# A change to a kernel

A Trainium2 kernel in Tile for eight cores. Each change is traced through the code before it is run; then its result is given, and at the end why.

## The inputs

From the reference program:

~~~python
kernel_name = 'mk_adj_preln_d4_adj_r2_e67ba2'
~~~

The reference program's inputs, by name, type and shape, before any split over the cores:

~~~text
x: bfloat16 [4096, 128]
adj: bfloat16 [4096, 4096]
L0_gnn_W1: bfloat16 [128, 256]
L0_gnn_b1: bfloat16 [256]
L0_gnn_W2: bfloat16 [256, 128]
L0_gnn_b2: bfloat16 [128]
L1_gnn_beta: bfloat16 [1]
L2_gnn_W: bfloat16 [2, 128, 64]
L2_gnn_a_self: bfloat16 [2, 64]
L2_gnn_a_neigh: bfloat16 [2, 64]
L2_gnn_bias: bfloat16 [128]
L3_gnn_W: bfloat16 [4, 128, 128]
L3_gnn_a_src: bfloat16 [4, 128]
L3_gnn_a_tgt: bfloat16 [4, 128]
~~~

## The kernel

This version passes the check below. Parts that the changes do not touch are left out, as marked.

~~~python
from contextlib import ExitStack
from concourse import mybir
import concourse.bass as bass
import concourse.kernels.custom_comms.mesh as mesh
F32 = mybir.dt.float32
BF = mybir.dt.bfloat16
F16 = mybir.dt.float16
A = mybir.AluOpType
AF = mybir.ActivationFunctionType
X = mybir.AxisListType.X
ET = mybir.EngineType
G = [list(range(8))]
STAGE = 4
THETA0 = 4.8828122e-4
NEG = 1e9
# ... lines 16 to 18 left out
def kernel(tc, ins, outs):
    nc = tc.nc
    V, S, T, P = nc.vector, nc.scalar, nc.tensor, nc.gpsimd
    def gather(out, in_):
        mesh.tile_mesh_allgather_device(tc, out, in_, "R p f -> S p R f", replica_groups=G)
    class Fill:
        def __init__(self):
            self.q = []
        def __call__(self, n=1):
            for _ in range(min(n, len(self.q))):
# ... lines 29 to 35 stand in the diff
        lp = l0.enter_context(tc.sbuf_pool(name="l0", bufs=1))
        R0, R1, R2, R3, R4 = [big.tile([128, 16384], BF, name="R%d" % i) for i in range(5)]
        S.preload_act_table_set("natural_log_exp_and_others")
        xb = R2[:, 512:1024].rearrange("p (b d) -> p b d", b=4)
        nc.sync.dma_start(out=xb, in_=ins["x"].rearrange("(p b) d -> p b d", b=4))
        adjn = R0[:].rearrange("p (r b j) -> p r b j", r=8, b=4)
        adjd = ins["adj"].rearrange("(p b) j -> p b j", b=4)
        def load(eng, r):
            eng.dma_start(out=adjn[:, r], in_=adjd[:, :, r * 512:(r + 1) * 512])
        for r in range(5):
            load(nc.sync, r)
        W1 = lp.tile([128, 256], F32, name="W1")
        W2 = lp.tile([128, 2, 128], F32, name="W2")
        W1b = R2[:, 0:256]
        W2b = R2[:, 256:512].rearrange("p (k d) -> p k d", k=2)
        b1 = lp.tile([128, 2], F32, name="b1")
        b2 = lp.tile([1, 128], F32, name="b2")
        beta = sb.tile([128, 1], F32, name="beta")
        bias2 = sb.tile([128, 128], F32, name="bias2")
        Wc2 = sb.tile([128, 2, 64], BF, name="Wc2")
        av2 = sb.tile([128, 2, 2, 64], BF, name="av2")
        W3 = sb.tile([128, 4, 128], BF, name="W3")
        av3 = sb.tile([128, 2, 4, 128], BF, name="av3")
        idf = sb.tile([128, 128], F32, name="idf")
        P.memset(idf[:], 0.0)
        P.affine_select(out=idf[:], in_=idf[:], compare_op=A.not_equal, fill=1.0, base=0,
                        pattern=[[-1, 128]], channel_multiplier=1)
        P.dma_start(out=b1[:], in_=ins["L0_gnn_b1"].rearrange("(k f) -> f k", k=2))
        P.dma_start(out=b2[:], in_=ins["L0_gnn_b2"].rearrange("(o d) -> o d", o=1))
        P.dma_start(out=beta[:], in_=ins["L1_gnn_beta"][:].partition_broadcast(128))
        P.dma_start(out=bias2[:], in_=ins["L2_gnn_bias"][:].partition_broadcast(128))
        ones1 = sb.tile([128, 128], F32, name="ones1")
        V.memset(ones1[:], 1.0)
        epsln = sb.tile([128, 1], F32, name="epsln")
        V.memset(epsln[:], 1e-5)
        epsn = sb.tile([128, 1], F32, name="epsn")
        V.memset(epsn[:], 1e-7)
        idb = sb.tile([128, 128], BF, name="idb")
        id9 = sb.tile([128, 128], BF, name="id9")
        SEL = sb.tile([128, 512], BF, name="SEL")
        SPL = sb.tile([128, 4, 32], BF, name="SPL")
        RB = sb.tile([128, 2, 4, 32], BF, name="RB")
        RC = sb.tile([128, 2, 4, 32], BF, name="RC")
        wa2 = sb.tile([128, 4], F32, name="wa2")
        wa3 = sb.tile([128, 8], F32, name="wa3")
        junk = sb.tile([128, 128], F32, name="junk")
        junka = sb.tile([128, 128], F32, name="junka")
        Xr = sb.tile([128, 4, 128], F32, name="Xr")
        Q = sb.tile([128, 4, 128], F32, name="Q")
        rs = sb.tile([128, 4], F32, name="rs")
        def weights_dot(out, w, a):
            V.tensor_tensor_reduce(out=junk[:, 0:w.shape[-1]], in0=w, in1=a, scale=1.0, scalar=0.0,
                                   op0=A.mult, op1=A.add, accum_out=out)
        def small(name, shape=(128, 4)):
            return wk.tile(list(shape), F32, name=name)
        def dot4(out, in0, in1):
            for b in range(4):
                V.tensor_tensor_reduce(out=junk[:], in0=in0(b), in1=in1(b), scale=1.0, scalar=0.0,
                                       op0=A.mult, op1=A.add, accum_out=out[:, b:b + 1])
        def stats(src):
# ... lines 96 to 100 left out
            S.activation(out=lv[:], in_=mv[:, :, 1], func=AF.Ln, bias=epsln[:])
            S.activation(out=rs[:], in_=lv[:], func=AF.Exp, scale=-0.5)
            for b in range(4):
                V.tensor_scalar(out=Q[:, b, :], in0=src[:, b, :], scalar1=mv[:, b, 0:1], scalar2=0.0,
                                op0=A.subtract, op1=A.max)
        def sumsq_q(lo):
            ss = small("ssq")
            for b in range(2):
                S.activation(out=junka[:, lo:], in_=Q[:, b + 2, lo:], func=AF.Square, accum_out=ss[:, b + 2:b + 3])
            for b in range(2):
                V.tensor_tensor_reduce(out=junk[:, lo:], in0=Q[:, b, lo:], in1=Q[:, b, lo:], scale=1.0, scalar=0.0,
                                       op0=A.mult, op1=A.add, accum_out=ss[:, b:b + 1])
            return ss
        def split3(dst, src, shape):
            r = wk.tile(shape, F32, name="sp%d" % shape[1])
            V.tensor_copy(out=dst[0], in_=src)
            V.tensor_tensor(out=r[:], in0=src, in1=dst[0], op=A.subtract)
            V.tensor_copy(out=dst[1], in_=r[:])
# ... lines 119 to 129 stand in the diff
        EA = R2[:].rearrange("p (b r c q) -> p b r c q", b=4, r=8, c=4)
        mt = R4[:, 0:2048].rearrange("p (b j) -> p b j", b=4)
        amax = sb.tile([128, 4], BF, name="amax")
        T0 = sb.tile([128, 4], F32, name="T0")
# ... lines 134 to 138 left out
        def transposes(r):
            for c2 in (2 * r, 2 * r + 1):
                pt = pt0.tile([128, 2, 512], BF, name="pt")
                for k in range(2):
                    bj = (c2 * 2 + k) % 4
                    for b in range(4):
                        T.transpose(pt[:, k, b * 128:(b + 1) * 128],
                                    adjn[:, r, b, bj::4], idb[:])
                (S.copy if c2 % 2 == 0 or r < 2 else V.tensor_copy)(out=adjT[:, c2 * 2:c2 * 2 + 2, :], in_=pt[:])
        def rowmax(r):
            if r == 1:
                V.tensor_tensor(out=mt[:], in0=adjn[:, 0], in1=adjn[:, 1], op=A.max)
            elif r > 1:
                V.tensor_tensor(out=mt[:], in0=mt[:], in1=adjn[:, r], op=A.max)
        for t in (SPL, RB, RC, SEL):
            V.memset(t[:], 0.0)
        for g in range(4):
            V.memset(SEL[32 * g:32 * g + 3, :], 1.0)
        V.memset(SPL[:, :, 6:12], 1.0)
        stats(xb)
        ss = sumsq_q(1)
        V.tensor_copy(out=idb[:], in_=idf[:])
        r2_ = small("r2_")
        tt(r2_, rs, rs, A.mult)
        ss0, gL, LL = small("ss0"), small("gL"), small("LL")
        tt(ss0, ss, r2_, A.mult)
        g1 = log_gain(ss0, "g1")
        tt(gL, g1, rs, A.mult)
        Lf = lp.tile([128, 4, 128], F32, name="Lf")
        L16 = lp.tile([128, 512], F16, name="L16")
        V.memset(Q[:, :, 0:1], 0.0)
        for b in range(2):
            V.tensor_scalar(out=L16[:, b * 128:(b + 1) * 128], in0=Q[:, b, :], scalar1=gL[:, b:b + 1], scalar2=None,
# ... lines 172 to 189 stand in the diff
                for b in range(4):
                    T.matmul(y(b), lhsT=adjT[:, c, b * 128:(b + 1) * 128], rhs=Lall[:, r, bj * 128:(bj + 1) * 128],
                             start=(c == 0 and b % 2 == 0), stop=(c == 31 and b % 2 == 1), skip_group_check=True)
        transposes(0)
        V.tensor_scalar(out=id9[:], in0=idf[:], scalar1=NEG, scalar2=None, op0=A.mult)
        for b in range(4):
            V.tensor_scalar(out=Lf[:, b, :], in0=Q[:, b, :], scalar1=gL[:, b:b + 1], scalar2=None, op0=A.mult)
        tt(LL, g1, g1, A.mult)
        tt(LL, LL, ss0, A.mult)
        V.tensor_copy(out=Xr[:], in_=xb)
        for r in range(1, 5):
            transposes(r)
            rowmax(r)
        for r in range(5, 8):
# ... lines 204 to 211 stand in the diff
        arow = sb.tile([128, 512], BF, name="arow")
# ... lines 213 to 235 stand in the diff
                T.matmul(ap_[:, b * 128:(b + 1) * 128], lhsT=amax[:, b:b + 1].to_broadcast([128, 128]), rhs=idb[:],
                         start=True, stop=True)
            V.tensor_copy(out=arow[:], in_=ap_[:])
        wps = ps2.tile([128, 512], F32, name="wps")
        def warm(n, wps=wps):
            for _ in range(n):
                T.matmul(wps[:], lhsT=idb[:], rhs=SEL[:], start=True, stop=True)
        def misc():
            V.tensor_scalar(out=T0[:], in0=amax[:], scalar1=-1.0, scalar2=1.0, op0=A.mult, op1=A.add)
            V.tensor_scalar(out=T0[:], in0=T0[:], scalar1=-1e9, scalar2=None, op0=A.mult)
            for h in range(2):
                V.memset(RB[:, h, :, 3 * h:3 * h + 3], 1.0)
                split3([RB[:, h, :, 9 + k] for k in range(3)], T0[:], [128, 4])
        def dots(k):
            for h in range(2):
# ... lines 251 to 264 stand in the diff
        tt(ss3, ss3, YL, A.add)
        tt(ss3, ss3, g2, A.mult)
        tt(ss3, ss3, LL, A.add)
        V.tensor_scalar(out=ss3[:], in0=ss3[:], scalar1=1e-14, scalar2=None, op0=A.max)
        l3, rn3, n3, ep, em, f3 = [small(k) for k in ("l3", "rn3", "n3", "ep", "em", "f3")]
        S.activation(out=l3[:], in_=ss3[:], func=AF.Ln)
        S.activation(out=n3[:], in_=l3[:], func=AF.Exp, scale=0.5)
        S.activation(out=ep[:], in_=n3[:], func=AF.Exp)
        S.activation(out=em[:], in_=n3[:], func=AF.Exp, scale=-1.0)
        S.activation(out=rn3[:], in_=l3[:], func=AF.Exp, scale=-0.5)
        fa(2)
        Y = lp.tile([128, 4, 128], F32, name="Y")
        for b in range(4):
            V.scalar_tensor_tensor(out=Y[:, b, :], in0=y(b), scalar=g2[:, b:b + 1], in1=Lf[:, b, :],
                                   op0=A.mult, op1=A.add)
        tt(f3, ep, em, A.subtract)
        V.scalar_tensor_tensor(out=f3[:], in0=f3[:], scalar=0.5, in1=rn3[:], op0=A.mult, op1=A.mult)
        tt(ep, ep, em, A.add)
        for b in range(4):
            V.tensor_scalar(out=Y[:, b, :], in0=Y[:, b, :], scalar1=f3[:, b:b + 1], scalar2=None, op0=A.mult)
        V.tensor_scalar(out=Y[:, :, 0], in0=ep[:], scalar1=0.5, scalar2=None, op0=A.mult)
        fT = lp.tile([128, 512], F32, name="fT")
# ... lines 287 to 303 stand in the diff
                         skip_group_check=True)
            for k in range(2):
# ... lines 306 to 312 stand in the diff
        def finish():
            ob = sb.tile([128, 512], BF, name="ob")
            oall = gp.tile([128, 8, 512], BF, name="oall", tag="ga")
            V.tensor_copy(out=ob[:], in_=Xr[:].rearrange("p b d -> p (b d)"))
            gather(oall[:], ob[:])
            ov = outs[0].rearrange("(r p b) d -> p r (b d)", r=8, b=4)
            nc.sync.dma_start(out=ov[:, 0:4], in_=oall[:, 0:4])
# ... lines 320 to 325 stand in the diff
        l1 = ctx(ExitStack())
        lp = l1.enter_context(tc.sbuf_pool(name="l1", bufs=1))
# ... lines 328 to 334 stand in the diff
        S.activation(out=rnn[:], in_=ssn[:], func=AF.Ln, bias=epsn[:])
        S.activation(out=rnn[:], in_=rnn[:], func=AF.Exp, scale=-0.5)
        fa(1)
        h1 = lp.tile([128, 4, 130], BF, name="h1")
        V.memset(h1[:, :, 128:130], 1.0)
        tt(rnn, rnn, rs, A.mult)
        xh = lp.tile([128, 4, 128], BF, name="xh")
        for b in range(4):
            V.tensor_scalar(out=xh[:, b, :], in0=Q[:, b, :], scalar1=rnn[:, b:b + 1], scalar2=None, op0=A.mult)
        for b in range(4):
            V.tensor_scalar(out=h1[:, b, 0:128], in0=Q[:, b, :], scalar1=rs[:, b:b + 1], scalar2=None, op0=A.mult)
        xT = lp.tile([128, 512], BF, name="xT")
# ... lines 347 to 356 stand in the diff
        gather(h1a[:], h1[:].rearrange("p b d -> p (b d)"))
        h1v = h1a[:].rearrange("p r (c d) -> p r c d", c=4)
        for _ in range(20):
            fv(1)
            fa(1)
        fa(99)
        PT = R4[:].rearrange("p (c i) -> p c i", i=512)
        rec = small("rec")
        with tc.psum_pool(name="pc", bufs=3) as pc, tc.psum_pool(name="po", bufs=1) as po:
            o1 = [po.tile([128, 2, 130], F32, name="o1%d" % k) for k in range(2)]
            def cosine(c2):
# ... lines 368 to 377 stand in the diff
                    r, bj = divmod(c, 4)
                    for b in range(4):
                        T.matmul(o1[b // 2][:, b % 2, 0:129], lhsT=PT[:, c, b * 128:(b + 1) * 128],
                                 rhs=h1v[:, r, bj, 0:129],
                                 start=(c == 0 and b % 2 == 0), stop=(c == 31 and b % 2 == 1), skip_group_check=True)
# ... lines 383 to 385 left out
            for c2 in range(16):
                mix(c2)
                if c2 + 3 < 16:
                    cosine(c2 + 3)
            for k in range(2):
                V.reciprocal(out=rec[:, 2 * k:2 * k + 2], in_=o1[k][:, :, 128])
            for b in range(4):
                V.scalar_tensor_tensor(out=Xr[:, b, :], in0=o1[b // 2][:, b % 2, 0:128], scalar=rec[:, b:b + 1],
                                       in1=Xr[:, b, :], op0=A.mult, op1=A.add)
# ... lines 395 to 397 left out
        l2 = ctx(ExitStack())
        lp = l2.enter_context(tc.sbuf_pool(name="l2", bufs=1))
        stats(Xr)
        HH = lp.tile([128, 4, 2, 66], BF, name="HH")
        LP = R4[:, 8192:9216].rearrange("p (r f) -> p r f", r=8)
# ... lines 403 to 406 left out
        nf = lp.tile([128, 32, 2], F32, name="nf")
        m2, mu, r2 = [lp.tile([128, 2, 4], F32, name=k) for k in ("m2", "mu", "r2")]
        o2 = lp.tile([128, 4, 128], F32, name="o2")
        sn = lp.tile([128, 4, 4], F32, name="sn")
        hT = lp.tile([128, 512], F32, name="hT", tag="u")
# ... lines 412 to 421 stand in the diff
            V.tensor_tensor(out=sn[:], in0=snp[:], in1=rs[:].unsqueeze(2).to_broadcast([128, 4, 4]), op=A.mult)
            nv = SPL[:, :, 0:6].rearrange("p b (h k) -> p b h k", k=3)
            split3([nv[:, :, :, k] for k in range(3)], sn[:, :, 2:4], [128, 4, 2])
            gather(SPLa[:], SPL[:].rearrange("p b k -> p (b k)"))
            hhp = ps4.tile([128, 4, 2, 64], F32, name="hhp")
            for b in range(4):
                T.matmul(hhp[:, b], lhsT=hTb[:, b * 128:(b + 1) * 128], rhs=Wc2[:], start=True, stop=True)
# ... lines 429 to 434 stand in the diff
        av = SPLa[:].rearrange("p r (c k) -> p (r c) k", c=4)[:, :, 0:6].rearrange("p c (h k) -> p c h k", k=3)
        M = R3[:].rearrange("p (c i) -> p c i", i=512)
        with tc.psum_pool(name="pt4", bufs=1) as pt4, tc.psum_pool(name="pz", bufs=3) as pz, \
                tc.psum_pool(name="po2", bufs=1) as po2:
            lpp = pt4.tile([128, 8, 128], BF, name="lpp", tag="tp")
# ... lines 440 to 466 stand in the diff
                    V.tensor_tensor(out=M[:, 0:w], in0=M[:, 0:w], in1=M[:, w:2 * w], op=A.max)
            def row_side():
# ... lines 469 to 474 stand in the diff
                        T.transpose(rbp[:, h, b * 128:(b + 1) * 128], RB4[:, h * 4 + b].rearrange("p g k -> p (g k)"), idb[:])
                S.copy(out=RAB[:], in_=rbp[:])
            def max_tail(h):
                mp = pt4.tile([128, 4, 128], BF, name="mp", tag="tp")
                for b in range(4):
# ... lines 480 to 487 stand in the diff
                rcp = pt4.tile([128, 512], BF, name="rcp", tag="tp")
# ... lines 489 to 509 stand in the diff
                    for b in range(4):
                        T.matmul(oo[:, b, 0:65], lhsT=PT[:, c % 16, b * 128:(b + 1) * 128], rhs=HHv[:, r, q, h, 0:65],
# ... lines 512 to 546 stand in the diff
        lp = ctx(tc.sbuf_pool(name="l3", bufs=1))
        EAn = R2[:].rearrange("p (b j) -> p b j", b=4)
        Fn = [R0[:, 0:8192], R0[:, 8192:16384], R3[:, 0:8192]]
        Fn = [f.rearrange("p (b j) -> p b j", b=4) for f in Fn]
        FT = [R1[:, 0:8192], R1[:, 8192:16384], R4[:, 0:8192], R4[:, 8192:16384]]
        FT = [f.rearrange("p (c i) -> p c i", i=512) for f in FT]
        h3a = R3[:, 8192:12288].rearrange("p (r f) -> p r f", r=8)
# ... lines 554 to 560 stand in the diff
        agl = lp.tile([128, 16], F32, name="agl")
        agh = lp.tile([128, 8, 16], F32, name="agh")
        Ag = lp.tile([128, 4], F32, name="Ag")
        wA, u2, cn = [lp.tile([128, 4, 4], F32, name=k) for k in ("wA", "u2", "cn")]
        cnb = lp.tile([128, 4, 4], BF, name="cnb")
        cbb = lp.tile([128, 4, 512], BF, name="cbb")
        crows = {}
        def crow_gather(h):
            crows[h] = gp.tile([128, 8, 512], BF, name="crow", tag="ga")
# ... lines 570 to 575 stand in the diff
            for b in range(4):
                S.activation(out=h3b[:, b * 128:(b + 1) * 128], in_=Q[:, b, :], func=AF.Copy, scale=rs[:, b:b + 1])
            anp = ps5.tile([128, 4, 8], F32, name="anp")
            for b in range(4):
                T.matmul(anp[:, b, :], lhsT=hT3[:, b * 128:(b + 1) * 128], rhs=wa3[:], start=True, stop=True)
            V.tensor_tensor(out=an[:], in0=anp[:], in1=rs[:].unsqueeze(2).to_broadcast([128, 4, 8]), op=A.mult)
            atp = ps5.tile([32, 128], F32, name="atp")
            T.transpose(atp[:], an[:].rearrange("p b h -> p (b h)"), idf[:])
            V.tensor_reduce(out=am[:], in_=atp[:], axis=X, op=A.max)
            V.tensor_scalar(out=ad[:], in0=idf[0:32, 0:32], scalar1=am[:], scalar2=None, op0=A.mult)
            agp = ps5.tile([128, 4, 8], F32, name="agp")
            T.matmul(agp[:].rearrange("p b h -> p (b h)"), lhsT=ones1[0:32, :], rhs=ad[:], start=True, stop=True)
# ... lines 588 to 590 left out
            V.tensor_tensor(out=cn[:], in0=an[:, :, 4:8], in1=Ag[:].unsqueeze(1).to_broadcast([128, 4, 4]), op=A.add)
            V.tensor_scalar(out=cn[:], in0=cn[:], scalar1=0.0, scalar2=None, op0=A.max)
            S.activation(out=cnb[:], in_=cn[:], func=AF.Exp, scale=-0.8)
            V.tensor_tensor(out=wA[:], in0=an[:, :, 0:4], in1=Ag[:].unsqueeze(1).to_broadcast([128, 4, 4]), op=A.subtract)
            S.activation(out=u2[:], in_=wA[:], func=AF.Exp, scale=0.2)
            S.activation(out=wA[:], in_=wA[:], func=AF.Exp, scale=0.8)
            for h in range(4):
                bp = ps5.tile([128, 512], F32, name="bp", tag="bp", bufs=2)
                for b in range(4):
                    T.matmul(bp[:, b * 128:(b + 1) * 128], lhsT=cnb[:, b, h:h + 1].to_broadcast([128, 128]), rhs=idb[:],
                             start=True, stop=True)
                (V.tensor_copy if h == 0 else S.copy)(out=cbb[:, h, :], in_=bp[:])
                if h < 2:
# ... lines 604 to 623 stand in the diff
                T.transpose(fp[:, b * 128:(b + 1) * 128], Fn[s % 3][:, b, c * 128:(c + 1) * 128], idb[:])
            return fp
        def unload(s, c, fp, dve):
            out, ac = FT[s % 4][:, c, :], dl[:, s, c:c + 1]
            if dve:
                V.tensor_scalar(out=out, in0=fp[:], scalar1=1.0, scalar2=0.0, op0=A.mult, op1=A.add, accum_out=ac)
            else:
                S.activation(out=out, in_=fp[:], func=AF.Copy, accum_out=ac)
# ... lines 632 to 635 left out
        def den_recv(s):
            V.tensor_reduce(out=rd[:, s, :], in_=das[s][:].rearrange("p r c -> p c r"), axis=X, op=A.add)
            V.reciprocal(out=rd[:, s, :], in_=rd[:, s, :])
        def scale_pool(s):
            c0 = (s % 2) * 16
            P.tensor_tensor(out=Gt[s % 2][:], in0=h3v[:, c0:c0 + 16, :],
                            in1=rd[:, s, :].unsqueeze(2).to_broadcast([128, 16, 128]), op=A.mult)
# ... lines 643 to 647 left out
        def sum_u(s, c):
            if s % 2 == 0 and c == 0:
                ups[s // 2] = pu.tile([128, 512], F32, name="up", tag="up", bufs=2)
            T.matmul(ups[s // 2][:], lhsT=Gt[s % 2][:, c, :], rhs=FT[s % 4][:, c, :],
                     start=(s % 2 == 0 and c == 0), stop=(s % 2 == 1 and c == 15))
        def vals_a(h):
# ... lines 654 to 680 stand in the diff
        for s in range(8):
            hv = s // 2 - 2 if s % 2 == 0 and s >= 4 else None
            if s % 2 == 1 and s < 5:
                crow_gather(s // 2 + 2)
            if hv is not None:
                vals_a(hv)
            for c in range(16):
                fp = flip(s, c)
                if s >= 2:
# ... lines 690 to 712 stand in the diff
        vals_b(2)
        for c in range(16):
            sum_u(6, c)
        den_recv(7)
# ... lines 717 to 730 stand in the diff
~~~

## The check

Each version is built for the chip and then run in the instruction-level simulator with its race detector on. The run must end, and the outputs must be finite and agree with the reference within bounds. A version can fail by a data race, a semaphore race, a deadlock, NaN or inf, wrong values, a read of memory that it has not written, or a refusal by the build. The simulator fills memory that was never written with NaN and refuses most reads of bytes that still belong to an earlier tile. Tile gives a tile its slot at its first write; tiles of one tag take their slots in the order in which the code first writes them, while other ready work may be reordered; a deadlock over slots is found when the kernel is built.

## Change 1, to the kernel above

~~~diff
--- before.py
+++ after.py
@@ -29,7 +29,7 @@
                 self.q.pop(0)()
     with ExitStack() as stk:
         ctx = stk.enter_context
-        ctx(tc.manual_schedule(engines={ET.PE, ET.Activation, ET.DVE}))
+        ctx(tc.manual_schedule(engines={ET.PE, ET.Activation, ET.DVE, ET.SP}))
         big, sb = ctx(tc.sbuf_pool(name="big", bufs=1)), ctx(tc.sbuf_pool(name="sb", bufs=1))
         wk, gp = ctx(tc.sbuf_pool(name="wk", bufs=2)), ctx(tc.sbuf_pool(name="gp", bufs=2))
         l0 = ctx(ExitStack())
@@ -119,11 +119,13 @@
             V.tensor_tensor(out=dst[2], in0=r[:], in1=dst[1], op=A.subtract)
         def tt(out, a, b, op):
             V.tensor_tensor(out=out[:], in0=a[:], in1=b[:], op=op)
-        def log_gain(ss, name):
+        def log_gain(ss, name, between=None):
             lg, g = small(name + "l"), small(name)
             V.tensor_scalar(out=lg[:], in0=ss[:], scalar1=1e-14, scalar2=None, op0=A.max)
             S.activation(out=lg[:], in_=lg[:], func=AF.Ln)
             S.activation(out=g[:], in_=lg[:], func=AF.Exp, scale=-0.5)
+            if between:
+                between()
             V.tensor_scalar(out=g[:], in0=g[:], scalar1=THETA0, scalar2=1.0, op0=A.mult, op1=A.max)
             return g
         adjT = R1[:].rearrange("p (c i) -> p c i", i=512)
@@ -172,18 +174,20 @@
                             op0=A.mult)
         for b in range(2, 4):
             S.activation(out=L16[:, b * 128:(b + 1) * 128], in_=Q[:, b, :], func=AF.Copy, scale=gL[:, b:b + 1])
-        for r in range(5, 8):
-            load(nc.scalar, r)
-        nc.scalar.dma_start(out=W1b, in_=ins["L0_gnn_W1"][:, :])
-        nc.scalar.dma_start(out=W2b, in_=ins["L0_gnn_W2"].rearrange("(k f) d -> f k d", k=2))
-        nc.scalar.dma_start(out=Wc2[:], in_=ins["L2_gnn_W"].rearrange("h f d -> f h d"))
-        nc.scalar.dma_start(out=av2[:, 0], in_=ins["L2_gnn_a_self"].rearrange("h d -> (h d)").partition_broadcast(128))
-        nc.scalar.dma_start(out=av2[:, 1], in_=ins["L2_gnn_a_neigh"].rearrange("h d -> (h d)").partition_broadcast(128))
-        nc.scalar.dma_start(out=W3[:], in_=ins["L3_gnn_W"].rearrange("h f o -> f h o"))
-        nc.scalar.dma_start(out=av3[:, 0], in_=ins["L3_gnn_a_src"].rearrange("h d -> (h d)").partition_broadcast(128))
-        nc.scalar.dma_start(out=av3[:, 1], in_=ins["L3_gnn_a_tgt"].rearrange("h d -> (h d)").partition_broadcast(128))
         Lall = gp.tile([128, 8, 512], F16, name="Lall", tag="ga")
         gather(Lall[:], L16[:])
+        hold = lp.tile([1, 2], F16, name="hold")
+        nc.sync.dma_start(out=hold[:], in_=L16[0:1, 510:512])
+        for r in range(5, 8):
+            load(nc.sync, r)
+        nc.sync.dma_start(out=W1b, in_=ins["L0_gnn_W1"][:, :])
+        nc.sync.dma_start(out=W2b, in_=ins["L0_gnn_W2"].rearrange("(k f) d -> f k d", k=2))
+        nc.sync.dma_start(out=Wc2[:], in_=ins["L2_gnn_W"].rearrange("h f d -> f h d"))
+        nc.sync.dma_start(out=av2[:, 0], in_=ins["L2_gnn_a_self"].rearrange("h d -> (h d)").partition_broadcast(128))
+        nc.sync.dma_start(out=av2[:, 1], in_=ins["L2_gnn_a_neigh"].rearrange("h d -> (h d)").partition_broadcast(128))
+        nc.sync.dma_start(out=W3[:], in_=ins["L3_gnn_W"].rearrange("h f o -> f h o"))
+        nc.sync.dma_start(out=av3[:, 0], in_=ins["L3_gnn_a_src"].rearrange("h d -> (h d)").partition_broadcast(128))
+        nc.sync.dma_start(out=av3[:, 1], in_=ins["L3_gnn_a_tgt"].rearrange("h d -> (h d)").partition_broadcast(128))
         def agg(r):
             for bj in range(4):
                 c = r * 4 + bj
@@ -204,8 +208,7 @@
             agg(2 * (r - 5))
             agg(2 * (r - 5) + 1)
             transposes(r)
-            if r < 7:
-                rowmax(r)
+            rowmax(r)
         agg(6)
         agg(7)
         lt.close()
@@ -213,23 +216,24 @@
         ps2 = l0.enter_context(tc.psum_pool(name="ps2", bufs=1))
         DT = adjT
         BT = R3[:].rearrange("p (c i) -> p c i", i=512)
-        fv, fa = Fill(), Fill()
+        fv, fa, fm = Fill(), Fill(), Fill()
+        NB = 10
         def diff(q):
             sl = slice(q * 2, q * 2 + 2)
             V.tensor_tensor(out=DT[:, sl], in0=adjT[:, sl], in1=arow[:].unsqueeze(1).to_broadcast([128, 2, 512]),
                             op=A.subtract)
-            fa.q.append(lambda: expd(q))
+            if q < NB:
+                fa.q.append(lambda: expd(q))
         def expd(q):
             sl = slice(q * 2, q * 2 + 2)
             S.activation(out=BT[:, sl], in_=DT[:, sl], func=AF.Exp, scale=NEG)
         for q in range(16):
             fv.q.append(lambda q=q: diff(q))
-        def tree():
-            rowmax(7)
-            w = 256
-            while w >= 32:
+        def tree(w, last):
+            while w >= last:
                 V.tensor_tensor(out=mt[:, :, 0:w], in0=mt[:, :, 0:w], in1=mt[:, :, w:2 * w], op=A.max)
                 w //= 2
+        def row_of_max():
             V.tensor_reduce(out=amax[:], in_=mt[:, :, 0:32], axis=X, op=A.max)
             ap_ = ps2.tile([128, 512], F32, name="ap_")
             for b in range(4):
@@ -251,14 +255,14 @@
                 weights_dot(wa2[:, k * 2 + h:k * 2 + h + 1], Wc2[:, h, :], av2[:, k, h, :])
             for h in range(4):
                 weights_dot(wa3[:, k * 4 + h:k * 4 + h + 1], W3[:, h, :], av3[:, k, h, :])
-        fv.q += [misc, lambda: dots(0), lambda: dots(1)]
+        fm.q += [misc] + [lambda k=k: dots(k) for k in range(2)]
         fa.q.append(lambda: (S.copy(out=W1[:], in_=W1b), S.copy(out=W2[:], in_=W2b)))
         YY, YL = small("YY"), small("YL")
-        warm(12)
+        warm(30)
         for b in range(4):
             S.activation(out=junka[:], in_=y(b), func=AF.Square, accum_out=YY[:, b:b + 1])
         dot4(YL, y, lambda b: Lf[:, b, :])
-        g2 = log_gain(YY, "g2")
+        g2 = log_gain(YY, "g2", lambda: tree(256, 256))
         ss3 = small("ss3")
         V.tensor_scalar(out=YL[:], in0=YL[:], scalar1=2.0, scalar2=None, op0=A.mult)
         tt(ss3, g2, YY, A.mult)
@@ -287,17 +291,18 @@
         t1 = lp.tile([128, 2, 512], F32, name="t1")
         with tc.psum_pool(name="ps1", bufs=1) as ps1:
             op_ = ps1.tile([128, 512], F32, name="op_", tag="oa")
-            warm(4)
+            warm(3)
             for b in range(4):
                 T.transpose(op_[:, b * 128:(b + 1) * 128], Y[:, b, :], idf[:])
+            tree(128, 32)
             V.tensor_copy(out=fT[:], in_=op_[:])
             warm(2)
             w1p = [ps1.tile([128, 512], F32, name="w1p%d" % k, tag=("oa", "ob")[k]) for k in range(2)]
             for k in range(2):
                 T.matmul(w1p[k][:], lhsT=W1[:, k * 128:(k + 1) * 128], rhs=fT[:], start=True, stop=True)
-            tree()
-            S.activation(out=t1[:, 0, :], in_=w1p[0][:], func=AF.Relu, bias=b1[:, 0:1])
-            V.tensor_scalar(out=t1[:, 1, :], in0=w1p[1][:], scalar1=b1[:, 1:2], scalar2=0.0, op0=A.add, op1=A.max)
+            row_of_max()
+            for k in range(2):
+                S.activation(out=t1[:, k, :], in_=w1p[k][:], func=AF.Relu, bias=b1[:, k:k + 1])
             tp = [ps1.tile([128, 2, 128], F32, name="tp%d" % k) for k in range(2)]
             for b in range(4):
                 T.matmul(tp[b // 2][:, b % 2, :], lhsT=ones1[0:1, :], rhs=b2[:], start=(b % 2 == 0), stop=False,
@@ -306,7 +311,7 @@
                 for b in range(4):
                     T.matmul(tp[b // 2][:, b % 2, :], lhsT=t1[:, k, b * 128:(b + 1) * 128], rhs=W2[:, k, :],
                              start=False, stop=(k == 1), skip_group_check=True)
-            fv(3)
+            fv(5)
             fa(2)
             for k in range(2):
                 V.tensor_tensor(out=Xr[:, 2 * k:2 * k + 2], in0=Xr[:, 2 * k:2 * k + 2], in1=tp[k][:], op=A.add)
@@ -320,6 +325,7 @@
             nc.scalar.dma_start(out=ov[:, 4:8], in_=oall[:, 4:8])
         if STAGE == 1:
             fv(99)
+            fm(9)
             fa(99)
             return finish()
         l0.close()
@@ -328,7 +334,7 @@
         stats(Xr)
         ssn = sumsq_q(0)
         fv(1)
-        fa(1)
+        fa(2)
         tt(r2_, rs, rs, A.mult)
         tt(ssn, ssn, r2_, A.mult)
         rnn = small("rnn")
@@ -347,10 +353,13 @@
         xTb = lp.tile([128, 512], BF, name="xTb")
         with tc.psum_pool(name="ps3", bufs=1) as ps3:
             xp = ps3.tile([128, 512], BF, name="xp")
+            wps = ps3.tile([128, 512], F32, name="wps1")
+            warm(14, wps)
             for b in range(4):
                 T.transpose(xp[:, b * 128:(b + 1) * 128], xh[:, b, :], idb[:])
             V.tensor_copy(out=xT[:], in_=xp[:])
             V.tensor_scalar(out=xTb[:], in0=xp[:], scalar1=beta[:], scalar2=None, op0=A.mult)
+            warm(14, wps)
         xTa = gp.tile([128, 8, 512], BF, name="xTa", tag="ga")
         h1a = gp.tile([128, 8, 520], BF, name="h1a", tag="ga")
         gather(xTa[:], xT[:])
@@ -368,10 +377,16 @@
                 cp = pc.tile([128, 2, 512], F32, name="cp")
                 for k in range(2):
                     r, bj = divmod(c2 * 2 + k, 4)
-                    T.matmul(cp[:, k, :], lhsT=xTa[:, r, bj * 128:(bj + 1) * 128], rhs=xTb[:], start=True, stop=True)
+                    T.matmul(cp[:, k, :], lhsT=xTa[:, r, bj * 128:(bj + 1) * 128], rhs=xTb[:], start=True, stop=c2 < NB)
                 sl = slice(c2 * 2, c2 * 2 + 2)
+                if c2 >= NB:
+                    for k in range(2):
+                        T.matmul(cp[:, k, :], lhsT=id9[:], rhs=DT[:, c2 * 2 + k, :], start=False, stop=True)
                 S.activation(out=PT[:, sl], in_=cp[:], func=AF.Exp)
-                V.tensor_tensor(out=PT[:, sl], in0=PT[:, sl], in1=BT[:, sl], op=A.mult)
+                if c2 < NB:
+                    V.tensor_tensor(out=PT[:, sl], in0=PT[:, sl], in1=BT[:, sl], op=A.mult)
+                if c2 in (4, 6, 8):
+                    fm(1)
             def mix(c2):
                 for k in range(2):
                     c = c2 * 2 + k
@@ -412,10 +427,13 @@
         hTb = lp.tile([128, 512], BF, name="hTb", tag="v")
         with tc.psum_pool(name="ps4", bufs=1) as ps4:
             hp = ps4.tile([128, 512], F32, name="hp")
+            wps = ps4.tile([128, 512], F32, name="wps4")
+            warm(9, wps)
             for b in range(4):
                 T.transpose(hp[:, b * 128:(b + 1) * 128], Q[:, b, :], idf[:])
             V.tensor_copy(out=hT[:], in_=hp[:])
             S.copy(out=hTb[:], in_=hp[:])
+            warm(2, wps)
             snp = ps4.tile([128, 4, 4], F32, name="snp")
             for b in range(4):
                 T.matmul(snp[:, b, :], lhsT=hT[:, b * 128:(b + 1) * 128], rhs=wa2[:], start=True, stop=True)
@@ -429,6 +447,13 @@
             V.memset(HH[:, :, :, 64:66], 1.0)
             for b in range(4):
                 S.activation(out=HH[:, b, :, 0:64], in_=hhp[:, b], func=AF.Copy, scale=rs[:, b:b + 1])
+            warm(8, wps)
+        def exp_adj(k):
+            b, e = divmod(k, 4)
+            S.activation(out=EA[:, b, 2 * e:2 * e + 2].rearrange("p r c q -> p r q c"),
+                         in_=adjn[:, 2 * e:2 * e + 2, b, :].rearrange("p r (q c) -> p r q c", c=4), func=AF.Exp)
+        exp_adj(0)
+        exp_adj(1)
         HHa = gp.tile([128, 8, 528], BF, name="HHa", tag="ga")
         gather(HHa[:], HH[:].rearrange("p b h d -> p (b h d)"))
         HHv = HHa[:].rearrange("p r (c h d) -> p r c h d", c=4, h=2)
@@ -440,27 +465,31 @@
             for r in range(8):
                 T.transpose(lpp[:, r, :], SPLa[:, r, :], idb[:])
             V.tensor_copy(out=LP[:], in_=lpp[:])
-            def exp_adj(k):
-                b, e = divmod(k, 4)
-                S.activation(out=EA[:, b, 2 * e:2 * e + 2].rearrange("p r c q -> p r q c"),
-                             in_=adjn[:, 2 * e:2 * e + 2, b, :].rearrange("p r (q c) -> p r q c", c=4), func=AF.Exp)
-            def max_head(h):
+            def max_first(h, row_side):
+                for c2 in range(4):
+                    for c in (2 * c2, 2 * c2 + 1):
+                        V.tensor_scalar(out=M[:, c, :], in0=DT[:, c, :], scalar1=NEG, scalar2=nf[:, c, h:h + 1],
+                                        op0=A.mult, op1=A.add)
+                    if c2:
+                        V.tensor_tensor(out=M[:, 0:2], in0=M[:, 0:2], in1=M[:, 2 * c2:2 * c2 + 2], op=A.max)
+                for c2 in range(4, 16):
+                    mz = pz.tile([128, 2, 512], F32, name="mz", tag="zp")
+                    for k in range(2):
+                        g, r = (c2 * 2 + k) % 4, c2 // 2
+                        T.matmul(mz[:, k, :], lhsT=LP[32 * g:32 * g + 32, r, :], rhs=SEL[32 * g:32 * g + 32, :],
+                                 start=True, stop=False, tile_position=(32 * g, 0))
+                    for k in range(2):
+                        T.matmul(mz[:, k, :], lhsT=id9[:], rhs=DT[:, c2 * 2 + k, :], start=False, stop=True)
+                    S.copy(out=M[:, c2 * 2:c2 * 2 + 2, :], in_=mz[:])
+                    V.tensor_tensor(out=M[:, 0:2], in0=M[:, 0:2], in1=M[:, 2 * c2:2 * c2 + 2], op=A.max)
+                    if c2 == 6:
+                        row_side()
+                V.tensor_tensor(out=M[:, 0], in0=M[:, 0], in1=M[:, 1], op=A.max)
+            def max_second(h):
                 for q in range(4):
                     for c in range(q * 8, q * 8 + 8):
-                        if h == 0 and c % 8 > 1:
-                            continue
                         V.tensor_scalar(out=M[:, c, :], in0=DT[:, c, :], scalar1=NEG, scalar2=nf[:, c, h:h + 1],
                                         op0=A.mult, op1=A.add)
-                    if h == 0:
-                        for c2 in range(q * 4 + 1, q * 4 + 4):
-                            mz = pz.tile([128, 2, 512], F32, name="mz", tag="zp")
-                            for k in range(2):
-                                g, r = (c2 * 2 + k) % 4, c2 // 2
-                                T.matmul(mz[:, k, :], lhsT=LP[32 * g:32 * g + 32, r, :], rhs=SEL[32 * g:32 * g + 32, :],
-                                         start=True, stop=False, tile_position=(32 * g, 0))
-                            for k in range(2):
-                                T.matmul(mz[:, k, :], lhsT=id9[:], rhs=DT[:, c2 * 2 + k, :], start=False, stop=True)
-                            S.copy(out=M[:, c2 * 2:c2 * 2 + 2, :], in_=mz[:])
                     if q:
                         V.tensor_tensor(out=M[:, 0:8], in0=M[:, 0:8], in1=M[:, q * 8:q * 8 + 8], op=A.max)
                 for w in (4, 2, 1):
@@ -469,6 +498,7 @@
                 split3([RB[:, :, :, 6 + k] for k in range(3)], sn[:, :, 0:2].rearrange("p b h -> p h b"), [128, 2, 4])
                 V.tensor_copy(out=RB4[:], in_=RB[:].rearrange("p h b k -> p (h b) k").unsqueeze(2).to_broadcast(
                     [128, 8, 4, 32]))
+            def row_side_t():
                 rbp = pt4.tile([128, 2, 512], BF, name="rbp", tag="tp")
                 for h in range(2):
                     for b in range(4):
@@ -480,8 +510,8 @@
                     T.transpose(mp[:, b, :], M[:, 0, b * 128:(b + 1) * 128], idb[:])
                 V.tensor_reduce(out=mu[:, h, :], in_=mp[:], axis=X, op=A.max)
                 V.tensor_tensor(out=m2[:, h, :], in0=mu[:, h, :], in1=sn[:, :, h], op=A.add)
-                V.tensor_tensor(out=m2[:, h, :], in0=m2[:, h, :], in1=T0[:], op=A.add)
-                V.tensor_scalar(out=m2[:, h, :], in0=m2[:, h, :], scalar1=-1.0, scalar2=None, op0=A.mult)
+                V.scalar_tensor_tensor(out=m2[:, h, :], in0=m2[:, h, :], scalar=-1.0, in1=T0[:], op0=A.mult,
+                                       op1=A.subtract)
                 split3([RC[:, h, :, 6 + k] for k in range(3)], m2[:, h, :], [128, 4])
                 RC4 = lp.tile([128, 4, 4, 32], BF, name="RC4", tag="v")
                 V.tensor_copy(out=RC4[:], in_=RC[:, h].unsqueeze(2).to_broadcast([128, 4, 4, 32]))
@@ -489,21 +519,25 @@
                 for b in range(4):
                     T.transpose(rcp[:, b * 128:(b + 1) * 128], RC4[:, b].rearrange("p g k -> p (g k)"), idb[:])
                 V.tensor_copy(out=RCT[:, h, :], in_=rcp[:])
-            def scores(h, r):
+            zt = {}
+            def scores_a(h, r):
                 zs = [pz.tile([128, 2, 512], F32, name="zp", tag="zp") for _ in range(2)]
-                z = lambda q: zs[q // 2][:, q % 2, :]
+                z = zt[r] = lambda q: zs[q // 2][:, q % 2, :]
+                zt[r, 0], zt[r, 1] = zs
+                for q in range(4):
+                    T.matmul(z(q), lhsT=id9[:], rhs=DT[:, r * 4 + q, :], start=True, stop=False)
                 for q in range(4):
                     T.matmul(z(q), lhsT=LP[32 * q:32 * q + 32, r, :], rhs=RAB[32 * q:32 * q + 32, h, :],
-                             start=True, stop=False, tile_position=(32 * q, 0))
-                for q in range(4):
-                    T.matmul(z(q), lhsT=id9[:], rhs=DT[:, r * 4 + q, :], start=False, stop=False)
+                             start=False, stop=False, tile_position=(32 * q, 0))
+            def scores_c(h, r):
+                z = zt[r]
                 for q in range(4):
                     T.matmul(z(q), lhsT=LP[32 * q:32 * q + 32, r, :], rhs=RCT[32 * q:32 * q + 32, h, :],
                              start=False, stop=True, tile_position=(32 * q, 0))
                 for k in range(2):
-                    S.activation(out=PT[:, r % 4 * 4 + 2 * k:r % 4 * 4 + 2 * k + 2], in_=zs[k][:], func=AF.Exp)
-                if r % 2 == 0:
-                    exp_adj(8 + h * 4 + r // 2)
+                    S.activation(out=PT[:, r % 4 * 4 + 2 * k:r % 4 * 4 + 2 * k + 2], in_=zt[r, k][:], func=AF.Exp)
+                if h * 8 + r >= 2:
+                    exp_adj(h * 8 + r)
             def context(h, oo, r):
                 for q in range(4):
                     c = r * 4 + q
@@ -512,35 +546,42 @@
                                  start=(c == 0 and b == 0), stop=(c == 31 and b == 3), skip_group_check=True)
             def attend(h):
                 oo = po2.tile([128, 4, 66], F32, name="oo")
-                scores(h, 0)
+                scores_c(h, 0)
                 for r in range(8):
                     if r < 7:
-                        scores(h, r + 1)
+                        scores_a(h, r + 1)
+                        scores_c(h, r + 1)
                     context(h, oo, r)
                 return oo
+            e2 = lp.tile([128, 4, 128], F32, name="e2", tag="u")
             def norm2(h, oo):
+                hs = slice(h * 64, h * 64 + 64)
                 V.reciprocal(out=r2[:, h, :], in_=oo[:, :, 64])
-                V.tensor_tensor(out=o2[:, :, h * 64:(h + 1) * 64], in0=oo[:, :, 0:64],
+                V.tensor_tensor(out=o2[:, :, hs], in0=oo[:, :, 0:64],
                                 in1=r2[:, h, :].unsqueeze(2).to_broadcast([128, 4, 64]), op=A.mult)
-            for k in range(8):
-                exp_adj(k)
-            V.tensor_tensor(out=nf[:], in0=av[:, :, :, 0], in1=av[:, :, :, 1], op=A.add)
-            V.tensor_tensor(out=nf[:], in0=nf[:], in1=av[:, :, :, 2], op=A.add)
-            max_head(0)
-            row_side()
+                V.tensor_tensor(out=o2[:, :, hs], in0=o2[:, :, hs],
+                                in1=bias2[:, hs].unsqueeze(1).to_broadcast([128, 4, 64]), op=A.add)
+                V.tensor_scalar(out=e2[:, :, hs], in0=o2[:, :, hs], scalar1=0.0, scalar2=None, op0=A.min)
+            def elu2(h):
+                hs = slice(h * 64, h * 64 + 64)
+                S.activation(out=e2[:, :, hs], in_=e2[:, :, hs], func=AF.Exp)
+                V.scalar_tensor_tensor(out=o2[:, :, hs], in0=o2[:, :, hs], scalar=0.0, in1=Xr[:, :, hs],
+                                       op0=A.max, op1=A.add)
+                V.scalar_tensor_tensor(out=Xr[:, :, hs], in0=e2[:, :, hs], scalar=-1.0, in1=o2[:, :, hs],
+                                       op0=A.add, op1=A.add)
+            max_first(0, row_side)
+            row_side_t()
+            scores_a(0, 0)
             max_tail(0)
             oo = attend(0)
-            max_head(1)
+            max_second(1)
+            scores_a(1, 0)
+            max_tail(1)
             norm2(0, oo)
-            max_tail(1)
             oo = attend(1)
+            elu2(0)
             norm2(1, oo)
-            e2 = lp.tile([128, 4, 128], F32, name="e2", tag="u")
-            V.tensor_tensor(out=o2[:], in0=o2[:], in1=bias2[:].unsqueeze(1).to_broadcast([128, 4, 128]), op=A.add)
-            V.tensor_scalar(out=e2[:], in0=o2[:], scalar1=0.0, scalar2=None, op0=A.min)
-            S.activation(out=e2[:], in_=e2[:], func=AF.Exp)
-            V.scalar_tensor_tensor(out=o2[:], in0=o2[:], scalar=0.0, in1=Xr[:], op0=A.max, op1=A.add)
-            V.scalar_tensor_tensor(out=Xr[:], in0=e2[:], scalar=-1.0, in1=o2[:], op0=A.add, op1=A.add)
+            elu2(1)
         if STAGE == 3:
             return finish()
         l2.close()
@@ -554,7 +595,7 @@
         Gt = [R3[:, 12288 + 2048 * k:14336 + 2048 * k].rearrange("p (c d) -> p c d", d=128) for k in range(2)]
         stats(Xr)
         hT3 = lp.tile([128, 512], F32, name="hT3", tag="acc")
-        h3b = lp.tile([128, 512], BF, name="h3b", tag="ut")
+        h3b = lp.tile([128, 512], BF, name="h3b")
         an = lp.tile([128, 4, 8], F32, name="an")
         am = lp.tile([32, 1], F32, name="am")
         ad = lp.tile([32, 32], F32, name="ad")
@@ -570,6 +611,8 @@
             gather(crows[h][:], cbb[:, h, :])
         with tc.psum_pool(name="ps5", bufs=1) as ps5:
             hp = ps5.tile([128, 512], F32, name="hp3")
+            wps = ps5.tile([128, 512], F32, name="wps5")
+            warm(9, wps)
             for b in range(4):
                 T.transpose(hp[:, b * 128:(b + 1) * 128], Q[:, b, :], idf[:])
             V.tensor_copy(out=hT3[:], in_=hp[:])
@@ -604,20 +647,21 @@
                     crow_gather(h)
             gather(h3a[:], h3b[:])
         acc = lp.tile([128, 512], F32, name="acc")
-        UT = lp.tile([128, 512], BF, name="UT", tag="ut")
+        UT = lp.tile([128, 512], BF, name="UT")
+        acc2 = lp.tile([128, 512], F32, name="acc2")
         dl = lp.tile([128, 8, 16], F32, name="dl")
         rd = lp.tile([128, 8, 16], F32, name="rd")
         pf = ctx(tc.psum_pool(name="pf", bufs=5))
         pu = ctx(tc.psum_pool(name="pu", bufs=1))
         ups, vst = {}, {}
         h3v = h3a[:].rearrange("p r (c d) -> p (r c) d", d=128)
-        def weights3(s, b, lo=0, hi=2048):
+        def weights3(s, b, lo=0, hi=2048, eng=None):
             h, j0 = s // 2, (s % 2) * 2048
             cr = crows[h][:].rearrange("p r c -> p (r c)")
             f = Fn[s % 3][:, b, lo:hi]
             V.tensor_scalar(out=f, in0=cr[:, j0 + lo:j0 + hi], scalar1=wA[:, b, h:h + 1], scalar2=u2[:, b, h:h + 1],
                             op0=A.max, op1=A.mult)
-            V.tensor_tensor(out=f, in0=f, in1=EAn[:, b, j0 + lo:j0 + hi], op=A.mult)
+            (eng or V).tensor_tensor(out=f, in0=f, in1=EAn[:, b, j0 + lo:j0 + hi], op=A.mult)
         def flip(s, c):
             fp = pf.tile([128, 512], BF, name="fp")
             for b in range(4):
@@ -654,27 +698,22 @@
             S.copy(out=UT[:], in_=ups[h][:])
         def vals_b(h):
             vst[h] = pu.tile([128, 512], F32, name="vp", tag="vp")
+            T.matmul(vst[h][:], lhsT=idb[:], rhs=h3b[:], start=True, stop=False)
             for b in range(4):
                 T.matmul(vst[h][:, b * 128:(b + 1) * 128], lhsT=UT[:, b * 128:(b + 1) * 128], rhs=W3[:, h, :],
-                         start=True, stop=True)
+                         start=False, stop=(b == 3), skip_group_check=True)
         def vals_c(h):
-            vt = lp.tile([128, 512], F32, name="vt")
-            ve = lp.tile([128, 512], F32, name="ve")
-            for b in range(4):
-                V.scalar_tensor_tensor(out=vt[:, b * 128:(b + 1) * 128], in0=Q[:, b, :], scalar=rs[:, b:b + 1],
-                                       in1=vst[h][:, b * 128:(b + 1) * 128], op0=A.mult, op1=A.add)
-            V.tensor_scalar(out=ve[:], in0=vt[:], scalar1=0.0, scalar2=None, op0=A.min)
-            vst[h] = (vt, ve)
+            if h == 0:
+                V.tensor_scalar(out=acc[:], in0=vst[h][:], scalar1=0.0, scalar2=None, op0=A.max)
+            else:
+                V.scalar_tensor_tensor(out=acc[:], in0=vst[h][:], scalar=0.0, in1=acc[:], op0=A.max, op1=A.add)
         def vals_d(h):
-            vt, ve = vst[h]
-            S.activation(out=ve[:], in_=ve[:], func=AF.Exp)
-        def vals_e(h):
-            vt, ve = vst[h]
-            if h == 0:
-                V.scalar_tensor_tensor(out=acc[:], in0=vt[:], scalar=0.0, in1=ve[:], op0=A.max, op1=A.add)
-            else:
-                V.scalar_tensor_tensor(out=vt[:], in0=vt[:], scalar=0.0, in1=ve[:], op0=A.max, op1=A.add)
-                V.tensor_tensor(out=acc[:], in0=acc[:], in1=vt[:], op=A.add)
+            ve = acc2 if h == 0 else lp.tile([128, 512], F32, name="ve")
+            vn = lp.tile([128, 512], F32, name="vn")
+            S.activation(out=vn[:], in_=vst[h][:], func=AF.Relu, scale=-1.0)
+            S.activation(out=ve[:], in_=vn[:], func=AF.Exp, scale=-1.0)
+            if h:
+                (V if h == 3 else P).tensor_tensor(out=acc2[:], in0=acc2[:], in1=ve[:], op=A.add)
         for q in range(2):
             for b in range(4):
                 weights3(0, b, q * 1024, q * 1024 + 1024)
@@ -690,23 +729,21 @@
                     sum_u(s - 2, c)
                 if hv is not None and c == 3:
                     vals_b(hv)
-                if hv is not None and c == 8:
-                    vals_d(hv)
                 if c == 0 and s < 7:
-                    weights3(s + 1, 0)
+                    weights3(s + 1, 0, 0, 1024)
+                    weights3(s + 1, 0, 1024, 2048, P)
                 if c == 1 and s >= 1:
                     den_recv(s - 1)
                     scale_pool(s - 1)
                 if c == 2 and s < 7:
                     weights3(s + 1, 1)
-                if c == 6 and hv is not None:
-                    vals_c(hv)
                 if c == 7 and s < 7:
                     weights3(s + 1, 2)
-                if c == 10 and hv is not None:
-                    vals_e(hv)
-                unload(s, c, fp, c in (6, 13))
-                if c == 13 and s < 7:
+                if c == 9 and hv is not None:
+                    vals_c(hv)
+                    vals_d(hv)
+                unload(s, c, fp, c in (4, 8, 12))
+                if c == 12 and s < 7:
                     weights3(s + 1, 3)
             den_send(s)
         vals_a(2)
@@ -717,14 +754,14 @@
         scale_dve(7)
         vals_c(2)
         vals_d(2)
-        vals_e(2)
         for c in range(16):
             sum_u(7, c)
+        Xf = Xr[:].rearrange("p b d -> p (b d)")
+        V.tensor_scalar(out=Xf, in0=Xf, scalar1=-1.0, scalar2=None, op0=A.add)
         vals_a(3)
         vals_b(3)
         vals_c(3)
         vals_d(3)
-        vals_e(3)
-        V.tensor_scalar(out=acc[:], in0=acc[:], scalar1=0.25, scalar2=-1.0, op0=A.mult, op1=A.add)
-        V.tensor_tensor(out=Xr[:], in0=Xr[:], in1=acc[:].rearrange("p (b d) -> p b d", b=4), op=A.add)
+        tt(acc, acc, acc2, A.add)
+        V.scalar_tensor_tensor(out=Xf, in0=acc[:], scalar=0.25, in1=Xf, op0=A.mult, op1=A.add)
         finish()
~~~

### Trace

1. The hunks in order:
- SP joins the manually ordered engines.
- `log_gain` gains `between`.
- Loads 5–7 and eight weight loads move from ACT to SP behind a `hold` DMA.
- `rowmax(7)` moves into the loop.
- `expd` is queued only for q < `NB` = 10; `fm` takes `misc` and `dots`; `tree` is split.
- The counts of `warm` matmuls change in ps2, and `warm` matmuls appear in ps3, ps4 and ps5, with new one-bank tiles in these three.
- `cosine` gets an `id9`/`DT` accumulation for c2 >= 10.
- `exp_adj` moves before `gather(HHa[:], ...)`.
- `max_head` becomes `max_first`/`max_second`; `scores` splits in two; `norm2`/`elu2` work by half.
- The drive sequence after `elu2` is rewritten.
- Layer 3: `h3b` and `UT` lose tag `ut`, `acc2` and `vn` are new, part of `weights3` goes to Pool, and `vals_*` are rewritten.

2. SP order. The queue now holds x, loads 0–4, `hold`, loads 5–7, then weights. Can `hold` block something it needs? It reads `L16[0:1, 510:512]`, written by the b = 3 ACT copy, which needs x and `Q`. The x load sits ahead of `hold`, so this local cycle does not exist. PE reaches `transposes(5)` only after `agg(0)` and `agg(1)`, which need `Lall`, not these loads. `hold` is two F16 elements, owned by l0 and never read.

3. `rowmax(7)` and the tree. rowmax runs for r = 5, 6, 7. `tree(256, 256)` runs w = 256 only. `tree(128, 32)` runs 128, 64, 32. `row_of_max` then reduces `mt[:, :, 0:32]`. The fold is the same as before, and `mt` is complete at `amax`. `arow` is written before `fv(5)` pops the first `diff`.

4. Queues. `fa.q` starts with the W1/W2 copy, popped by `fa(2)` before `w1p`. `fv.q` holds 16 diffs: 5 + 1 + up to 20 in the later loop empties it. `fa` has drained expd 0–9 by `fa(99)`. `fm(1)` fires in `cosine` at c2 = 4, 6, 8, giving `misc`, `dots(0)`, `dots(1)`. `T0`, `RB[..9:12]` and `wa2` are therefore written before layer 2 reads them, and `wa3` before layer 3 does.

5. `cosine` at c2 = 9, 10, 15. At 9, stop is True and the `BT` multiply follows. At 10, `cp[:, k, :]` takes start=True, stop=False, then `id9` times `DT[:, 20 + k, :]` with stop=True. Each k is one 2 KiB bank. Does a start clear the other half? The Trainium skill's PSUM page makes the cleared region one bank by the written quadrants, so k = 1 leaves k = 0 alone. exp(cos + 1e9·diff) equals the old product.

6. PSUM counts. ps3: `xp`, `wps1`, two banks. ps4: `hp`, `wps4`, `snp`, `hhp`, four. ps5: hp3, wps5, anp, atp, agp, and bp twice, seven. pz 3×2, pt4 1 and po2 1 make eight. `warm` takes its tile as an argument and only writes it.

7. Layer 2 head. `exp_adj(0)` and `exp_adj(1)` write `EA`, which is R2. The drive list loses `for k in range(8): exp_adj(k)`; `scores_c` now calls `exp_adj(h * 8 + r)` for 2..15. Together that is 0..15, each once.

8. The same removed block also holds
`V.tensor_tensor(out=nf[:], in0=av[:, :, :, 0], in1=av[:, :, :, 1], op=A.add)` and
`V.tensor_tensor(out=nf[:], in0=nf[:], in1=av[:, :, :, 2], op=A.add)`.
Who writes `nf` now? The tile is made by `nf = lp.tile([128, 32, 2], F32, name="nf")`. `max_first(0, row_side)` at c2 = 0, c = 0 reads `scalar2=nf[:, c, h:h + 1]`, that is `nf[:, 0, 0:1]`; c = 7 reads `nf[:, 7, 0:1]`. `max_second(1)` reads `nf[:, 0, 1:2]` through `nf[:, 31, 1:2]`.

9. Could a writer stand elsewhere? The added lines between `av = SPLa[:]...` and `max_first(0, row_side)` include the definitions of `max_first`, `max_second`, `row_side_t`, `scores_a`, `scores_c`, `elu2` and their bodies; no `out=nf` is among the added lines. Context there shows `V.tensor_copy(out=LP[:], in_=lpp[:])` and nothing for `nf`. Lines 403–406, left out, come before the tile is made and before `av` exists. Line 383–385 and 395–397 are earlier still. `av` is now built and never read. So the first `V.tensor_scalar` of `max_first` reads a tile with no write at all.

10. What does that read meet? Tile gives a tile its slot at its first write, and `nf` has no write, so the read finds nothing written under that name. The read is on every schedule, since no instruction produces `nf`. The finding stands as a read of memory never written under that name.

11. Remaining layer 2. `scores_a(0, 0)` holds two of three zp slots; `scores_c(0, 0)` releases them before `scores_a(0, 1)` needs its second. `id9` with start=True opens each z bank, then row tile q adds RAB and later RCT in that bank. `-(mu + sn) - T0` equals the old `m2`. `norm2(0, oo)` reads `oo` before `attend(1)` writes the next one. `e2` with tag `u` follows `hT`, whose last reader is `snp`.

12. Layer 3 arithmetic. `vals_b` starts one bank with `idb` times `h3b`, then four column blocks add with start=False. ELU is max(x, 0) + exp(-relu(-x)) - 1; acc plus acc2, times 0.25, onto Xr - 1 gives the same value. Pool touches only SBUF in `acc2`, `ve` and `weights3`, which suits its lack of a PSUM port.

13. Space. Growth in l3 is 1024 (`UT` and `h3b` no longer shared) plus 2048 (`acc2`); `ve` and `vn` replace `vt` and `ve`. Printed tiles: big 163,840, gp 16,896, sb 15,616, l3 16,480, together 212,832 bytes per partition. The Trainium skill's SBUF page gives about 208 KiB, 212,992 bytes. The wk pool and the denominator tiles come on top, but their tags and homes are partly in left-out lines, and the stated limit is approximate. A refusal for space is a real possibility, though the exact total cannot be formed.

14. Weighing. The unwritten `nf` is certain from the printed lines, on every schedule, at the first instruction of `max_first`. The space refusal would come earlier, at the build, but rests on unseen amounts. A NaN would only be the downstream face of the same read. The forecast is a failure by reading `nf` with nothing ever written to it.

Verdict before the run: it reads memory that it has not written, or goes out of bounds (chance of passing: 3 in 100).

### Result

The version was refused by the build.

~~~text
ValueError: Not enough space for pool "l3" with 17.09375 kb per partition, max_allocated=0 in MemoryType.SB. There was 14.40625 kb per partition left
Pool allocated at kernel.py:588
~~~

## Why change 1 failed

Another version passed the same check. Against the failing version:

~~~diff
--- before.py
+++ after.py
@@ -53,9 +53,9 @@
         beta = sb.tile([128, 1], F32, name="beta")
         bias2 = sb.tile([128, 128], F32, name="bias2")
         Wc2 = sb.tile([128, 2, 64], BF, name="Wc2")
-        av2 = sb.tile([128, 2, 2, 64], BF, name="av2")
+        av2 = R2[:, 1024:1280].rearrange("p (k h d) -> p k h d", k=2, h=2)
         W3 = sb.tile([128, 4, 128], BF, name="W3")
-        av3 = sb.tile([128, 2, 4, 128], BF, name="av3")
+        av3 = R2[:, 1280:2304].rearrange("p (k h d) -> p k h d", k=2, h=4)
         idf = sb.tile([128, 128], F32, name="idf")
         P.memset(idf[:], 0.0)
         P.affine_select(out=idf[:], in_=idf[:], compare_op=A.not_equal, fill=1.0, base=0,
@@ -569,6 +569,8 @@
                                        op0=A.max, op1=A.add)
                 V.scalar_tensor_tensor(out=Xr[:, :, hs], in0=e2[:, :, hs], scalar=-1.0, in1=o2[:, :, hs],
                                        op0=A.add, op1=A.add)
+            V.tensor_tensor(out=nf[:], in0=av[:, :, :, 0], in1=av[:, :, :, 1], op=A.add)
+            V.tensor_tensor(out=nf[:], in0=nf[:], in1=av[:, :, :, 2], op=A.add)
             max_first(0, row_side)
             row_side_t()
             scores_a(0, 0)
@@ -698,10 +700,12 @@
             S.copy(out=UT[:], in_=ups[h][:])
         def vals_b(h):
             vst[h] = pu.tile([128, 512], F32, name="vp", tag="vp")
-            T.matmul(vst[h][:], lhsT=idb[:], rhs=h3b[:], start=True, stop=False)
+            for b in range(4):
+                T.matmul(vst[h][:, b * 128:(b + 1) * 128], lhsT=idb[:], rhs=h3b[:, b * 128:(b + 1) * 128],
+                         start=(b == 0), stop=False, skip_group_check=True)
             for b in range(4):
                 T.matmul(vst[h][:, b * 128:(b + 1) * 128], lhsT=UT[:, b * 128:(b + 1) * 128], rhs=W3[:, h, :],
-                         start=False, stop=(b == 3), skip_group_check=True)
+                         start=False, stop=True, skip_group_check=True)
         def vals_c(h):
             if h == 0:
                 V.tensor_scalar(out=acc[:], in0=vst[h][:], scalar1=0.0, scalar2=None, op0=A.max)
@@ -709,9 +713,8 @@
                 V.scalar_tensor_tensor(out=acc[:], in0=vst[h][:], scalar=0.0, in1=acc[:], op0=A.max, op1=A.add)
         def vals_d(h):
             ve = acc2 if h == 0 else lp.tile([128, 512], F32, name="ve")
-            vn = lp.tile([128, 512], F32, name="vn")
-            S.activation(out=vn[:], in_=vst[h][:], func=AF.Relu, scale=-1.0)
-            S.activation(out=ve[:], in_=vn[:], func=AF.Exp, scale=-1.0)
+            S.activation(out=ve[:], in_=vst[h][:], func=AF.Relu, scale=-1.0)
+            S.activation(out=ve[:], in_=ve[:], func=AF.Exp, scale=-1.0)
             if h:
                 (V if h == 3 else P).tensor_tensor(out=acc2[:], in0=acc2[:], in1=ve[:], op=A.add)
         for q in range(2):
~~~

The l3 pool no longer fits in SBUF. Per partition the message wants 17.09375 KiB (17,504 bytes) and finds 14.40625 KiB (14,752), so it is 2,752 bytes short.

The change added 3,072 bytes to l3:
- `UT` and `h3b` lost their shared `tag="ut"`, which costs 1,024.
- `acc2` costs 2,048.
- `vn` and `ve` merely replace `vt` and `ve`.

Without that growth l3 needs 14.09375 KiB, which left the passing kernel 320 bytes of room if the space left was the same (not run).

The repair works from both sides. Dropping `vn` and doing the two activations in `ve` takes 2,048 bytes from l3, leaving 15.09375 KiB. Moving `av2` (512 bytes) and `av3` (2,048 bytes) from the `sb` pool into R2 raises the space left to 16.90625 KiB. Neither is enough alone: without the `vn` cut l3 is 192 bytes over, and without the move 704 over.

This is a cure, because fewer bytes are reserved. The deciding rule, that a pool must fit in what the open pools leave, comes from the message. The Trainium skill's SBUF page gives the size of about 208 KiB.

On a chip. The build refuses this version, so no program exists and nothing reaches a chip.

The trace in hindsight. Step 13 reached the place and let it go: "the exact total cannot be formed". A lower bound was enough. Its 212,832 bytes left almost nothing of the about 208 KiB, before any of `wk`. That pool has `bufs=2`, and each `small` tile of the default shape (128, 4) is padded to 32 bytes, so one such name costs 64. The three names `ss0`, `gL` and `LL` alone cost 192, which already passes the limit. About twenty such names are printed. Calling the limit approximate replaced that addition. Its l3 sum, 16,480, is also a lower bound, since the message gives 17,504.

Step 14 then ranked the read of `nf` first, although a refusal for space precedes any run. Step 10's "on every schedule" holds of the printed code, since no printed line writes `nf`, but the build stopped at the refusal for space.

The missing `nf` sums found in steps 8 and 9 are a genuine second fault by the printed code (not run). The passing version restores both `V.tensor_tensor(out=nf[:], ...)` lines.

To carry over. When a change unshares a tag or adds tiles in a kernel close to the SBUF limit, add up the printed tiles of the pools open at the same time, each tag once at its largest tile, as a lower bound, including padding and `bufs`; if that bound already exceeds the limit, unseen tiles cannot rescue it, and the refusal comes before any fault of the run.
